# A change to a kernel

A Trainium2 kernel in raw Bass. Each change is traced through the code before it is run; then its result is given, and at the end why.

## The inputs

The reference program's inputs, by name, type and shape:

~~~text
x: float32 [1, 64, 512]
ctx_4096: float32 [1, 6272, 512]
mask_BxSxS2_ff0: float32 [1, 64, 6272]
L0_xattn_wq: float32 [512, 4096]
L0_xattn_wk: float32 [512, 1024]
L0_xattn_wv: float32 [512, 1024]
L0_xattn_wo: float32 [4096, 512]
L0_attn_w1: float32 [512, 512]
L0_attn_w2: float32 [512, 512]
L0_attn_b2: float32 [512]
L0_attn_sparse_mask: float32 [512, 512]
L0_ffn_W_res: float32 [16, 512]
L0_ffn_W_pre: float32 [4, 512]
L0_ffn_W_post: float32 [4, 512]
L0_ffn_H_res_base: float32 [4, 4]
L0_ffn_H_pre_base: float32 [4]
L0_ffn_H_post_base: float32 [4]
L0_ffn_gate: float32 [1]
L0_ffn_W_branch: float32 [128, 128]
~~~

## The kernel

This version passes the check below. Parts that the changes do not touch are left out, as marked.

~~~python
from contextlib import ExitStack
import concourse.bass as bass
from concourse import mybir
F32 = mybir.dt.float32
F32R = mybir.dt.float32r
F16 = mybir.dt.float16
ALU = mybir.AluOpType
ACT = mybir.ActivationFunctionType
AX_X = mybir.AxisListType.X
P = 128
D = 512
DC = D // P
TOK = 64
KEYS = 6272
HQ, HKV, DH = 32, 8, 128
HALF = DH // 2
KT = 7
BK = KT * P
NB = KEYS // BK
KEY_AT = (0, 4 * P, BK)
UNITS = HKV // 2
QC = HQ // HKV * TOK
VPIECES = 4
SCALE = float(DH) ** -0.5
EPS = 1e-5
RMS_EPS = 1.1920929e-07
NS = 4
SINK = 50
INV_TAU = 10.0
SPREAD_MAX = 57.0
SUM_SCALE = 2.0 ** -41
SPREAD_FLOOR = 80.0
assert NB * BK == KEYS and UNITS == 4
def key_piece(i):
    return slice(KEY_AT[i % 2], KEY_AT[i % 2 + 1])
def v_tiles(p):
    return range(2 * p, min(2 * p + 2, KT))
PT_TILES = (range(0, 4), range(4, KT))
LIFT = 32768.0
SC = 2 * DH
STAGED = [p for k in range(HKV) for p in (("wv" if k % 2 else "wk", k // 2), ("wq", 2 * k), ("wq", 2 * k + 1))]
def place_of(n):
    return n if n < 6 else 6 + (n - 6) % 3
def turn_of(n):
    return 1 if n < 6 else (n - 6) // 3 + 1
def halves():
    return slice(0, D // 2), slice(D // 2, D)
def need(eng, sem, value):
    if isinstance(value, int) and value <= 0:
        return
    eng.wait_ge(sem, value)
def perceiver(nc, A):
    with ExitStack() as ctx:
        def sb(name, shape, dt=F32):
            return ctx.enter_context(nc.sbuf_tensor(name, shape, dt))
        def ps(name, shape):
            return ctx.enter_context(nc.psum_tensor(name, shape, F32))
        def sem(name):
            return ctx.enter_context(nc.semaphore(name))
        base = -(-nc.sbuf_base // 32) * 32
        at = [base]
        def region(nbytes):
            here = at[0]
            at[0] += nbytes
            return here
        def place(name, shape, dt, where):
            return nc.alloc_sbuf_tensor_at(name, shape, dt, offset=where)
        R_WK_HI, R_WK_LO, R_WV_HI, R_WV_LO = (region(4 * DC * HKV * DH) for _ in range(4))
        R_CT_HI, R_CT_LO = (region(4 * DC * BK) for _ in range(2))
        R_V = region(4 * 2 * KT * 2 * DH)
        R_S = region(4 * 2 * BK)
        R_PLANES = region(2 * 2 * 2 * BK)
        R_TURNED = region(2 * 2 * KT * QC)
        R_PT = region(4 * 2 * KT * QC)
        R_KT = region(4 * 2 * 2 * BK)
        R_QT = region(4 * 2 * HQ * TOK)
        R_ROPE = region(4 * (3 * BK + 2 * BK))
        R_ACC = region(4 * HKV * QC)
        R_RAW = region(4 * KT * DC * P)
# ... lines 80 to 94 left out
        acc = place("acc", [P, HKV, QC], F32, R_ACC)
        ctx_raw = place("ctx_raw", [P, KT, DC, P], F32, R_RAW)
        STAGE_AT = [R_V, R_V + 4096, R_V + 8192, R_PT, R_PT + 4096, R_PT + 8192, R_RAW, R_RAW + 4096, R_RAW + 8192]
# ... lines 98 to 101 left out
        def both(name, shape, where):
            return place(name, shape, F32, where), place(name + "_lo", shape, F32R, where)
        WO_FIRST = [0, 4, 7, 11, 18, 25, 29, 32]
        WO_PARTS = len(WO_FIRST) - 1
# ... lines 106 to 134 left out
        xnT = sb("xnT", [P, DC, TOK])
        qtab = sb("qtab", [P, 2, TOK])
        bnst = sb("bnst", [TOK, 2, 6])
        mv = sb("mv", [TOK, 4])
        n_run = sb("n_run", [P, 2, 16])
        fac = sb("fac", [P, 16])
        rsum = sb("rsum", [P, 16])
        l_run = sb("l_run", [P, 16])
        l_inv = sb("l_inv", [P, 16])
        wf_sb = sb("wf_sb", [P, DC, 24])
        hb_sb = sb("hb_sb", [TOK, 24])
        gate_sb = sb("gate_sb", [TOK, 1])
        wb_sb = sb("wb_sb", [P, P])
        lg = sb("lg", [TOK, 24])
        zz = sb("zz", [TOK, 16])
        tt = sb("tt", [TOK, 16])
        ee = sb("ee", [TOK, 16])
        uu = sb("uu", [TOK, 4])
        vv = sb("vv", [TOK, 4])
        mx6 = sb("mx6", [TOK, 6])
        mx4 = sb("mx4", [TOK, 4])
        sm4 = sb("sm4", [TOK, 4])
        lns = sb("lns", [TOK, 4])
        sh = sb("sh", [TOK, 24])
        hp = sb("hp", [TOK, 8])
        hres = sb("hres", [TOK, 16])
        hsum = sb("hsum", [TOK, 4])
        kk = sb("kk", [TOK, 16])
        kz = [sb("kz_row", [TOK, NS, 8]), sb("kz_col", [TOK, NS, 8])]
        sq = sb("sq", [TOK, NS, 8])
        sx = sb("sx", [TOK, NS, 8])
        hg = sb("hg", [TOK, 16])
        gg = sb("gg", [TOK, 4])
        zlim = sb("zlim", [TOK, 4])
        sums = sb("sums", [TOK, NS])
        wide = sb("wide", [1, 2])
        wide_flag = sb("wide_flag", [1, 1], mybir.dt.int32)
        xn = place("xn", [TOK, D], F32, R_TURNED)
        b2_sb = place("b2_sb", [TOK, D], F32, R_TURNED + 2048)
        x1 = place("x1", [TOK, D], F32, R_S)
        x2 = place("x2", [TOK, D], F32, R_S + 2048)
        xf = place("xf", [TOK, D], F32, R_S + 4096)
        t0 = place("t0", [TOK, D], F32, R_S + 6144)
        ob = place("ob", [TOK, D], F32, R_S + 8192)
        ybr = place("ybr", [TOK, P], F32, R_S + 10752)
        xpT = place("xpT", [P, TOK], F32, R_S + 11264)
        w_pre, w_post, w_res = (place(name, [TOK, NS, TOK], F32, R_S + 11520 + 4 * NS * TOK * k)
                                for k, name in enumerate(("w_pre", "w_post", "w_res")))
        p_s = ps("p_s", [P, 2, 512])
        p_kv = [ps(f"p_kv{i}", [P, 512]) for i in range(4)]
        p_o = ps("p_o", [P, 512])
        p_f = ps("p_f", [P, 512])
# ... lines 187 to 206 left out
        q_products = sem("q_products")
# ... lines 208 to 220 left out
        factor_ready = sem("factor_ready")
        probs_ready = sem("probs_ready")
        sums_kept = sem("sums_kept")
        plane_hi_ready = sem("plane_hi_ready")
        planes_ready = sem("planes_ready")
        hi_turned = [sem(f"hi_turned{i}") for i in range(2)]
        lo_turned = [sem(f"lo_turned{i}") for i in range(2)]
        b2_loaded = sem("b2_loaded")
        pt_hi_ready = sem("pt_hi_ready")
        pt_lo_ready = sem("pt_lo_ready")
        pv_done = sem("pv_done")
        factor_spread = sem("factor_spread")
        acc_scaled = sem("acc_scaled")
        acc_added = sem("acc_added")
        acc_cleared = sem("acc_cleared")
        dve_step = sem("dve_step")
        act_step = sem("act_step")
        pool_step = sem("pool_step")
        pe_step = sem("pe_step")
        out_stored = sem("out_stored")
        sk_shifted = sem("sk_shifted")
        sk_exp = sem("sk_exp")
# ... lines 243 to 250 left out
        PE_XNT = 1
        PE_Y, PE_X1T, PE_Z, PE_XNT3, PE_LOGITS, PE_WIDE, PE_XPT, PE_BR, PE_BASE, PE_OUT = 6, 7, 8, 10, 11, 12, 13, 14, 15, 16
        DVE_VAR, DVE_XN, DVE_XNT = 6, 7, 8
        DVE_MIX = DVE_XNT
        DVE_LINV = DVE_MIX + 2 + 1
        DVE_MIXED = DVE_LINV + 2
        DVE_VAR2, DVE_XN2, DVE_XNT2 = DVE_MIXED + 6, DVE_MIXED + 7, DVE_MIXED + 8
        DVE_Z = DVE_XNT2 + 1
        DVE_VAR3, DVE_XF = DVE_Z + 1 + 6, DVE_Z + 1 + 7
        DVE_SQ, DVE_XNT3, DVE_MS = DVE_XF + 1, DVE_XF + 2, DVE_XF + 3
        DVE_GATE = DVE_MS + 3
        DVE_LG = DVE_GATE + 1
        DVE_SHIFT = DVE_LG + 3
        DVE_SPREAD = DVE_SHIFT + 1
        DVE_HP = DVE_SPREAD + 3
        DVE_FLAG = DVE_HP + 2
        DVE_HG = DVE_FLAG + 1
        DVE_END = DVE_HG + 3 * NS
        ACT_GELU, ACT_GATE, ACT_K, ACT_HP, ACT_GX, ACT_PRE, ACT_XPT, ACT_POST, ACT_YBR, ACT_RES, ACT_END = 1, 3, 4, 5, 6, 7, 8, 9, 10, 11, 12
# ... lines 270 to 272 left out
        def _(sp):
# ... lines 274 to 287 left out
            def load_rope(b):
                need(sp, k_products, 16 * b)
                sp.dma_start(cos_sb[:, :], A["cosT"][:, bass.ds(b * BK, BK)]).then_inc(rope_loaded, 16)
                sp.dma_start(sin_sb[:, :], A["sinT"][:, bass.ds(b * BK, BK)]).then_inc(rope_loaded, 16)
            def load_ctx(b, t):
                need(sp, ctx_hi_ready, KT * (b - 1) + t + 1)
                need(sp, ctx_lo_ready, KT * (b - 1) + t + 1)
                sp.dma_start(ctx_raw[:, t, :, :],
                             A["ctxT"][:, bass.ds(b * BK + t * P, P)].rearrange("(c p) n -> p c n", p=P)
                             ).then_inc(ctx_loaded[t], 16)
            def turn_probs(h, i):
                for plane, written, read, done in ((0, plane_hi_ready, pt_hi_ready, hi_turned),
                                                   (1, planes_ready, pt_lo_ready, lo_turned)):
                    sp.wait_ge(written, 2 * h + i + 1)
                    need(sp, read, 2 * (h - 1) + i + 1)
                    sp.dma_start_transpose(turned[:, i, plane, :, :], planes[:, i, plane, :]).then_inc(done[i], 16)
            def load_mask(b):
                need(sp, scores_masked, 16 * b)
                for h in range(2):
                    sp.dma_start(mask_sb[h * TOK:(h + 1) * TOK, :], A["mask"][:, bass.ds(b * BK, BK)]
                                 ).then_inc(mask_loaded, 16)
            sp.dma_start(x_sb[0:TOK, :], A["x"]).then_inc(x_loaded, 16)
            sp.dma_start(ident[:, :], A["ident"]).then_inc(ident_loaded, 16)
            load_stage(0)
            load_ctx(0, 0)
            load_ctx(0, 1)
# ... lines 314 to 329 left out
            for h in range(HKV):
                if h + 3 < HKV:
                    for r in range(3):
                        load_stage(3 * (h + 3) + r)
                if h == HKV - 2:
                    load_rope(1)
                if h == HKV - 1:
                    load_mask(1)
                for i in range(2):
                    turn_probs(h, i)
                if h == HKV - 3:
                    sp.wait_ge(w_hi_ready, HKV)
                    sp.wait_ge(w_lo_ready, HKV)
                    sp.wait_ge(q_projected, 2 * HKV)
                    for t in range(KT):
                        load_ctx(1, t)
            def sp_block(b):
                for h in range(HKV):
                    if h == HKV - 2:
                        load_rope(b + 1)
                    if h == HKV - 1:
                        load_mask(b + 1)
                    for i in range(2):
                        turn_probs(HKV * b + h, i)
                    for t in range(2 * h, min(2 * h + 2, KT)):
                        load_ctx(b + 1, t)
            for b in range(1, NB - 1):
                sp_block(b)
            def load_wo(i):
                a, z = WO_FIRST[i], WO_FIRST[i + 1]
                sp.dma_start(wo_raw[i], A["wo"][a * P:z * P, :].rearrange("(h p) n -> p h n", p=P)
                             ).then_inc(wo_loaded[i], 16)
            sp.wait_ge(ctx_hi_ready, KT * NB)
            sp.wait_ge(ctx_lo_ready, KT * NB)
            for h in range(HKV):
                if h == HKV - 1:
                    sp.wait_ge(v_projected, 16 * NB)
                    load_wo(2)
                    load_wo(3)
                for i in range(2):
                    turn_probs(HKV * (NB - 1) + h, i)
                    if (h, i) == (HKV - 1, 0):
                        sp.wait_ge(scores_ready, 16 * NB)
                        load_wo(4)
                if h < 2:
                    load_wo(h)
                elif h == 2:
                    sp.wait_ge(k_projected, 16 * NB - 8)
                    sp.dma_start(w1_sb, A["w1"].rearrange("(c p) n -> p c n", p=P)).then_inc(w12_loaded, 16)
                elif h == 3:
                    sp.dma_start(w2t_sb, A["w2t"].rearrange("(c p) n -> p c n", p=P)).then_inc(w12_loaded, 16)
                elif h == 6:
                    sp.wait_ge(k_projected, 16 * NB)
                    sp.dma_start(smask_sb, A["smask"].rearrange("(c p) n -> p c n", p=P)).then_inc(smask_loaded, 16)
# ... lines 384 to 395 left out
        def split_matmul(out, w_hi, w_lo, x_hi, x_lo, start, stop):
            nc.tensor.matmul(out, w_hi, x_hi, start=start, stop=False)
            nc.tensor.matmul(out, w_hi, x_lo, start=False, stop=False)
            return nc.tensor.matmul(out, w_lo, x_hi, start=False, stop=stop)
        def pe_project_k(pe, b, g, i):
            u = UNITS * b + g
            head = 2 * g + i // 2
            need(pe, v_lo_ready, 4 * (u - 1) + i + 1)
            if i < 2 and g == 0:
                tiles = KT * b + (i + 1) * KT // 2 + 1 - i
                pe.wait_ge(ctx_hi_ready, tiles)
                pe.wait_ge(ctx_lo_ready, tiles)
            if i == 0 and isinstance(b, int) and b == 0:
                pe.wait_ge(w_lo_ready, 2 * g + 1)
            cols = key_piece(i)
            for c in range(DC):
                w = slice(head * DH, (head + 1) * DH)
                last = split_matmul(p_kv[i][:, 0:cols.stop - cols.start], wk_hi[:, c, w], wk_lo[:, c, w],
                                    ct_hi[:, c, cols], ct_lo[:, c, cols], c == 0, c == DC - 1)
            last.then_inc(k_projected, 1)
        def pe_project_v(pe, b, g, i):
            u = UNITS * b + g
            pe.wait_ge(k_products, 4 * u + i + 1)
            if i == 0 and isinstance(b, int) and b == 0:
                pe.wait_ge(w_lo_ready, 2 * g + 2)
            for j, t in enumerate(v_tiles(i)):
                for c in range(DC):
                    k = slice(t * P, (t + 1) * P)
                    w = slice(g * 2 * DH, (g + 1) * 2 * DH)
                    last = split_matmul(p_kv[i][:, j * 2 * DH:(j + 1) * 2 * DH], ct_hi[:, c, k], ct_lo[:, c, k],
                                        wv_hi[:, c, w], wv_lo[:, c, w], c == 0, c == DC - 1)
            last.then_inc(v_projected, 1)
        def pe_project_q(pe, k):
            need(pe, q_products, k)
            for r in range(2):
                n = 3 * k + 1 + r
                pe.wait_ge(stage_loaded[place_of(n)], 16 * turn_of(n))
                for j in range(2):
                    for c in range(DC):
                        last = nc.tensor.matmul(p_f[:, QC + (2 * r + j) * TOK:QC + (2 * r + j + 1) * TOK],
                                                stage[place_of(n)][:, c, j * DH:(j + 1) * DH], xnT[:, c, :],
                                                start=(c == 0), stop=(c == DC - 1))
                last.then_inc(q_projected, 1)
        def pe_scores(pe, b, g, s, i):
            u = UNITS * b + g
            h = 2 * u + s
            if i == 0:
                if isinstance(b, int) and b == 0:
                    pe.wait_ge(q_lo_ready, 2 * g + s + 1)
            need(pe, scores_masked, 2 * h + i)
            q = slice((2 * g + s) * QC + i * P, (2 * g + s) * QC + (i + 1) * P)
            for f in range(2):
                if i == 0:
                    pe.wait_ge(k_lo_ready, 4 * u + 2 * s + f + 1)
                k = key_piece(f)
                last = split_matmul(p_s[:, f, 0:k.stop - k.start], qt_hi[:, q], qt_lo[:, q], kt_hi[:, s, k], kt_lo[:, s, k], True, True)
            last.then_inc(scores_ready, 1)
        def pe_spread(pe, h, s, g, src):
            for i in range(2):
                col = 2 * (2 * g + s) + i
                last = nc.tensor.transpose(p_f[:, i * P:(i + 1) * P], src[:, col:col + 1].to_broadcast([P, P]), ident[:, :])
            last.then_inc(factor_spread, 1)
        def pe_pv(pe, h, s, p, v_count):
            if p == 0:
                pe.wait_ge(pt_hi_ready, 2 * h + 2)
                pe.wait_ge(pt_lo_ready, 2 * h + 2)
                need(pe, acc_added, h)
            pe.wait_ge(v_lo_ready, v_count + 2 * p + 2)
            for t in PT_TILES[p]:
                w = slice(s * DH, (s + 1) * DH)
                last = split_matmul(p_o[:, 0:QC], v_hi[:, t, w], v_lo[:, t, w], pt_hi[:, t, :], pt_lo[:, t, :],
                                    t == 0, t == KT - 1)
            last.then_inc(pv_done, 1)
        def pe_slot(pe, b, g, s, prev=True, last=False):
            u = UNITS * b + g
            h = 2 * u + s
            pg, psn = (g, 0) if s else ((g - 1) % UNITS, 1)
            v_count = 4 * u if s else 4 * (u - 1)
            def fill(i):
                if s == 0:
                    pe_project_v(pe, b, g, i)
                elif g < UNITS - 1:
                    pe_project_k(pe, b, g + 1, i)
                elif not last:
                    pe_project_k(pe, b + 1, 0, i)
                else:
                    pe_mix(pe, i)
            if prev:
                pe.wait_ge(factor_ready, 2 * h)
                need(pe, acc_scaled, h - 1)
                if b == 0:
                    pe.wait_ge(q_products, min(h + 2, HKV))
                pe_spread(pe, h - 1, psn, pg, fac)
            pe_scores(pe, b, g, s, 0)
            fill(0)
            if b == 0 and h + 2 < HKV:
                need(pe, acc_scaled, h)
                pe_project_q(pe, h + 2)
            pe_scores(pe, b, g, s, 1)
            if s == 1:
                fill(1)
            if prev:
                pe_pv(pe, h - 1, psn, 0, v_count)
            fill(1 + s)
            if prev:
                pe_pv(pe, h - 1, psn, 1, v_count)
            for i in range(2 + s, VPIECES):
                if last and (g, s, i) == (UNITS - 1, 1, VPIECES - 1):
# ... lines 504 to 506 left out
        def pe_inverse(pe, k):
            if k < 2:
                pe.wait_ge(dve_step, DVE_LINV)
                pe.wait_ge(scores_masked, 16 * NB)
            else:
                pe.wait_ge(acc_normal, k - 1)
            for i in range(4):
                col = 4 * k + i
                last = nc.tensor.transpose(p_s[:, k % 2, i * P:(i + 1) * P],
                                           l_inv[:, col:col + 1].to_broadcast([P, P]), ident[:, :])
            last.then_inc(inv_spread, 1)
        def pe_mix(pe, i):
            if i == 0:
                pe.wait_ge(w12_loaded, 32)
            pe.wait_ge(v_lo_ready, 16 * NB - 3 + i)
            for c in range(DC):
                last = nc.tensor.matmul(p_kv[i][:, :], w1_sb[:, c, i * P:(i + 1) * P], w2t_sb[:, c, :],
                                        start=(c == 0), stop=(c == DC - 1))
            last.then_inc(pe_step, 1)
        @block.tensor
        def _(pe):
            def keep_awake(n):
                for _ in range(n):
                    nc.tensor.transpose(p_s[:, 0, 0:P], ident[:, :], ident[:, :])
# ... lines 531 to 541 left out
            def pe_block(b, first=False, last=False):
                for g in range(UNITS):
                    for s in range(2):
                        pe_slot(pe, b, g, s, prev=not (first and g == 0 and s == 0), last=last)
# ... lines 546 to 564 left out
            v_count = 16 * NB - 4
            pe.wait_ge(factor_ready, 2 * h + 2)
            pe.wait_ge(acc_scaled, h)
            pe_spread(pe, h, 1, UNITS - 1, fac)
            pe_inverse(pe, 2)
# ... lines 570 to 575 left out
            def transpose_rows(src):
                for c in range(DC):
                    last = nc.tensor.transpose(p_f[:, c * TOK:(c + 1) * TOK], src[:, c * P:(c + 1) * P], ident[0:TOK, 0:TOK])
                last.then_inc(pe_step, 1)
# ... lines 580 to 595 left out
            pe.wait_ge(dve_step, DVE_SPREAD)
            nc.tensor.transpose(p_kv[3][0:1, 0:TOK], zlim[:, 0:1], ident[0:TOK, 0:TOK]).then_inc(pe_step, 1)
            def stream(n):
                return slice(n * P, (n + 1) * P)
# ... lines 600 to 620 left out
        def act_v_hi(act, b, g, i):
            u = UNITS * b + g
            act.wait_ge(v_projected, 4 * u + i + 1)
            need(act, pv_done, 2 * (2 * u - 1) + i // 2 + 1)
            n = len(v_tiles(i)) * 2 * DH
            nc.scalar.activation(v_hi[:, 2 * i:2 * i + len(v_tiles(i)), :].rearrange("p t n -> p (t n)"),
                                 p_kv[i][:, 0:n], ACT.Copy).then_inc(v_hi_ready, 1)
        def act_k_hi(act, b, g, i):
            u = UNITS * b + g
            act.wait_ge(k_rotated, 4 * u + i + 1)
            f = key_piece(i)
            nc.scalar.activation(kt_hi[:, i // 2, f], rc[:, f], ACT.Copy).then_inc(k_hi_ready, 1)
        def act_pt(act, h, i):
            need(act, pv_done, 2 * h)
            if isinstance(h, int) and h == 0:
                act.wait_ge(q_projected, 4)
            q = slice(i * P, (i + 1) * P)
            for plane, dst, ready, landed in ((0, pt_hi, pt_hi_ready, hi_turned), (1, pt_lo, pt_lo_ready, lo_turned)):
                act.wait_ge(landed[i], 16 * (h + 1))
                nc.scalar.activation(dst[:, :, q], turned[:, i, plane, :, :], ACT.Copy, scale=1.0 / LIFT).then_inc(ready, 1)
        def act_exp(act, b, g, s, i):
            n = 2 * (2 * (UNITS * b + g) + s) + i
            col = 2 * (2 * g + s) + i
            c = slice(col, col + 1)
            act.wait_ge(scores_masked, n + 1)
            nc.scalar.activation(fac[:, c], n_run[:, (b + 1) % 2, c], ACT.Exp, bias=n_run[:, b % 2, c], scale=-1.0
                                 ).then_inc(factor_ready, 1)
            nc.scalar.activation(scores[:, i, :], scores[:, i, :], ACT.Exp, bias=n_run[:, b % 2, c], scale=-1.0,
                                 accum_out=rsum[:, c]).then_inc(probs_ready, 1)
        def act_plane(act, b, g, s, i):
            h = 2 * (UNITS * b + g) + s
            act.wait_ge(probs_ready, 2 * h + i + 1)
            need(act, hi_turned[i], 16 * h)
            nc.scalar.activation(planes[:, i, 0, :], scores[:, i, :], ACT.Copy, scale=LIFT).then_inc(plane_hi_ready, 1)
        def act_wo_hi(act, i):
            act.wait_ge(wo_loaded[i], 16)
            if i < 2:
                act.wait_ge(v_projected, 16 * NB - 8)
            elif i < 4:
                act.wait_ge(v_projected, 16 * NB)
            elif i == 4:
                act.wait_ge(scores_ready, 16 * NB)
            else:
                act.wait_ge(pe_step, PE_XNT + VPIECES)
            nc.scalar.activation(wo_hi[i], wo_raw[i], ACT.Copy).then_inc(wo_hi_ready[i], 1)
        def act_acc_hi(act, k):
            act.wait_ge(acc_normal, k + 1)
            if k == 3:
                act.wait_ge(acc_lo_ready, 2)
            for n in range(2 * k, 2 * k + 2):
                nc.scalar.activation(acc2[n][:, :, 0, :], acc[:, n, :].rearrange("p (r t) -> p r t", t=TOK), ACT.Copy
                                     ).then_inc(acc_hi_ready, 1)
        @block.scalar
        def _(act):
            def w_hi(k):
                n = 3 * k
                act.wait_ge(stage_loaded[place_of(n)], 16 * turn_of(n))
                dst = (wv_hi if k % 2 else wk_hi)[:, :, k // 2 * SC:(k // 2 + 1) * SC]
                nc.scalar.activation(dst, stage[place_of(n)][:, :, :], ACT.Copy).then_inc(w_hi_ready, 1)
            def ctx_hi(b, t):
                act.wait_ge(ctx_loaded[t], 16 * (b + 1))
                need(act, v_projected, 16 * (b - 1) + 13 + t // 2)
                nc.scalar.activation(ct_hi[:, :, t * P:(t + 1) * P], ctx_raw[:, t, :, :], ACT.Copy).then_inc(ctx_hi_ready, 1)
            def q_hi(k):
                act.wait_ge(q_rotated, k + 1)
                nc.scalar.activation(qt_hi[:, k * QC:(k + 1) * QC], rq[:, :], ACT.Copy).then_inc(q_hi_ready, 1)
            w_hi(0)
            for t in range(KT):
# ... lines 689 to 694 left out
            q_hi(1)
            def act_slot(b, g, s, prev=True, last=False):
                h = 2 * (UNITS * b + g) + s
                def keys(i):
                    if g < UNITS - 1:
                        act_k_hi(act, b, g + 1, i)
                    elif not last:
                        act_k_hi(act, b + 1, 0, i)
                def split_ctx(at, *tiles):
                    if (g, s) == (UNITS - 1, at) and not last:
                        for t in tiles:
                            ctx_hi(b + 1, t)
# ... lines 707 to 745 left out
            def act_block(b, first=False, last=False):
                for g in range(UNITS):
                    for s in range(2):
                        act_slot(b, g, s, prev=not (first and g == 0 and s == 0), last=last)
# ... lines 750 to 764 left out
            act.wait_ge(dve_step, DVE_SHIFT)
            nc.scalar.activation(kk[:, :], sh[:, 0:16], ACT.Exp, scale=INV_TAU).then_inc(act_step, 1)
            nc.scalar.activation(hp[:, :], sh[:, 16:24], ACT.Exp).then_inc(act_step, 1)
            act.wait_ge(sk_cleared, 4)
            for r, order in ((1, "j i"), (0, "i j")):
                nc.scalar.activation(kz[r][:, :, 0:7:2], sh[:, 0:16].rearrange(f"p (i j) -> p {order}", j=NS), ACT.Exp,
                                     scale=INV_TAU).then_inc(kz_ready, 1)
            def diagonals(dst, weights):
                for n in range(NS):
                    last = nc.scalar.activation(dst[:, n, :], ident[0:TOK, 0:TOK], ACT.Copy, scale=weights[:, n:n + 1])
                last.then_inc(act_step, 1)
# ... lines 776 to 779 left out
            act.wait_ge(pe_step, PE_XPT)
            nc.scalar.activation(xpT[:, :], p_f[:, 0:TOK], ACT.Copy).then_inc(act_step, 1)
            diagonals(w_post, hp[:, NS:2 * NS])
            act.wait_ge(pe_step, PE_BR)
# ... lines 784 to 786 left out
            with act.If(again == 1):
                with act.Fori(0, SINK) as it:
                    for r in range(2):
                        act.wait_ge(sk_shifted, 2 * it + r + 1)
                        nc.scalar.activation(ee[:, :], tt[:, :], ACT.Exp).then_inc(sk_exp, 1)
                        act.wait_ge(sk_summed, 2 * it + r + 1)
                        nc.scalar.activation(lns[:, :], sm4[:, :], ACT.Ln).then_inc(sk_ln, 1)
                act.wait_ge(sk_shifted, 2 * SINK + 1)
                nc.scalar.activation(hres[:, :], tt[:, :], ACT.Exp).then_inc(sk_exp, 1)
            act.wait_ge(dve_step, DVE_HG)
            diagonals(w_res, hg[:, 3 * NS:4 * NS])
# ... lines 798 to 800 left out
        def _(pool):
            def w_lo(k):
                n = 3 * k
                cols = slice(k // 2 * SC, (k // 2 + 1) * SC)
                hi, lo = (wv_hi, wv_lo) if k % 2 else (wk_hi, wk_lo)
                pool.wait_ge(stage_loaded[place_of(n)], 16 * turn_of(n))
                pool.wait_ge(w_hi_ready, k + 1)
                nc.gpsimd.tensor_tensor(lo[:, :, cols], stage[place_of(n)][:, :, :], hi[:, :, cols].bitcast(F32),
                                        ALU.subtract).then_inc(w_lo_ready, 1)
            def rotate_q(k):
                pool.wait_ge(q_products, k + 1)
                nc.gpsimd.tensor_tensor(rq[:, :], rq[:, :], rqs[:, :], ALU.add).then_inc(q_rotated, 1)
                pool.wait_ge(q_rotated, k + 1)
                pool.wait_ge(q_hi_ready, k + 1)
                cols = slice(k * QC, (k + 1) * QC)
                nc.gpsimd.tensor_tensor(qt_lo[:, cols], rq[:, :], qt_hi[:, cols].bitcast(F32), ALU.subtract
                                        ).then_inc(q_lo_ready, 1)
            def rotate(b, g, i):
                u = UNITS * b + g
                pool.wait_ge(k_products, 4 * u + i + 1)
                f = key_piece(i)
                nc.gpsimd.tensor_tensor(rc[:, f], rc[:, f], rs[:, f], ALU.add
                                        ).then_inc(k_rotated, 1)
                pool.wait_ge(k_rotated, 4 * u + i + 1)
                pool.wait_ge(k_hi_ready, 4 * u + i + 1)
                nc.gpsimd.tensor_tensor(kt_lo[:, i // 2, f], rc[:, f], kt_hi[:, i // 2, f].bitcast(F32),
                                        ALU.subtract).then_inc(k_lo_ready, 1)
# ... lines 828 to 839 left out
            def wo_low(i):
                pool.wait_ge(wo_hi_ready[i], 1)
                nc.gpsimd.tensor_tensor(wo_lo[i], wo_raw[i], wo_hi[i].bitcast(F32), ALU.subtract).then_inc(wo_lo_ready[i], 1)
# ... lines 843 to 868 left out
        def _(dve):
            count = [0]
            def step(ins, expect=None, wait=True):
                count[0] += 1
                ins.then_inc(dve_step, 1)
                if wait:
                    dve.wait_ge(dve_step, count[0])
                assert expect is None or expect == count[0], (expect, count[0])
            def half_stats(src, k, half):
                step(nc.vector.bn_stats(bnst[:, k, :], src[:, half]))
            def layer_stats(var_at):
                step(nc.vector.bn_aggr(mv[:, 0:2], bnst[:, :, :]))
                step(nc.vector.tensor_scalar(mv[:, 1:2], mv[:, 1:2], EPS, None, ALU.add), var_at)
            def normalise(dst, src, pool_at, at):
                dve.wait_ge(pool_step, pool_at)
                step(nc.vector.tensor_scalar(dst[:, :], src[:, :], mv[:, 0:1], mv[:, 2:3], ALU.subtract, ALU.mult), at)
            def ctx_lo(b, t):
                dve.wait_ge(ctx_hi_ready, KT * b + t + 1)
                dve.wait_ge(ctx_loaded[t], 16 * (b + 1))
                k = slice(t * P, (t + 1) * P)
                nc.vector.tensor_tensor(ct_lo[:, :, k], ctx_raw[:, t, :, :], ct_hi[:, :, k].bitcast(F32), ALU.subtract
                                        ).then_inc(ctx_lo_ready, 1)
            def q_rope(k):
# ... lines 892 to 895 left out
                def heads(x):
                    return x.rearrange("p (h t) -> p h t", t=TOK)
                for dst, frm, tab in ((rq, slice(0, P), 0), (rqs, slice(0, HALF), 1), (rqs, slice(HALF, P), 1)):
                    src = frm if tab == 0 else slice(HALF - frm.start, P + HALF - frm.stop)
                    last = nc.vector.tensor_tensor(heads(dst[frm, :]), heads(p_f[src, QC:2 * QC]),
                                                   qtab[src, tab:tab + 1, :].to_broadcast([frm.stop - frm.start, 4, TOK]),
                                                   ALU.mult)
                last.then_inc(q_products, 1)
            def k_rope(b, g, i):
                u = UNITS * b + g
# ... lines 906 to 916 left out
            def v_low(b, g, i):
                u = UNITS * b + g
                dve.wait_ge(v_hi_ready, 4 * u + i + 1)
                n = len(v_tiles(i))
                tiles = slice(2 * i, 2 * i + n)
                nc.vector.tensor_tensor(v_lo[:, tiles, :].rearrange("p t n -> p (t n)"), p_kv[i][:, 0:n * 2 * DH],
                                        v_hi[:, tiles, :].bitcast(F32).rearrange("p t n -> p (t n)"), ALU.subtract
                                        ).then_inc(v_lo_ready, 1)
            def plane_low(b, g, s, i):
                h = 2 * (UNITS * b + g) + s
                dve.wait_ge(plane_hi_ready, 2 * h + i + 1)
                need(dve, lo_turned[i], 16 * h)
                nc.vector.scalar_tensor_tensor(out=planes[:, i, 1, :], in0=scores[:, i, :], scalar=LIFT,
                                               in1=planes[:, i, 0, :], op0=ALU.mult, op1=ALU.subtract
                                               ).then_inc(planes_ready, 1)
            def mask_scores(b, g, s, i):
                h = 2 * (UNITS * b + g) + s
                n = 2 * h + i
                col = 2 * (2 * g + s) + i
                c = slice(col, col + 1)
                dve.wait_ge(scores_ready, n + 1)
                if i == 0:
                    if g == 0 and s == 0:
                        dve.wait_ge(mask_loaded, 32 * (b + 1))
                    need(dve, scores_masked, 2 * h)
                need(dve, planes_ready, 2 * (h - 1) + i + 1)
                nc.vector.tensor_tensor_reduce(out=scores[:, i, :],
                                               in0=p_s[:, :, :].rearrange("p f n -> p (f n)")[:, 0:BK], in1=mask_sb[:, :],
                                               scale=-1.0, scalar=n_run[:, (b + 1) % 2, c], op0=ALU.add, op1=ALU.min,
                                               accum_out=n_run[:, b % 2, c]).then_inc(scores_masked, 1)
            def keep_sums(h, g, s):
                dve.wait_ge(probs_ready, 2 * h + 2)
                dve.wait_ge(factor_ready, 2 * h + 2)
                need(dve, sums_kept, 2 * h)
                for i in range(2):
                    c = slice(2 * (2 * g + s) + i, 2 * (2 * g + s) + i + 1)
                    nc.vector.scalar_tensor_tensor(out=l_run[:, c], in0=l_run[:, c], scalar=fac[:, c], in1=rsum[:, c],
                                                   op0=ALU.mult, op1=ALU.add).then_inc(sums_kept, 1)
            def acc_scale(h, head):
                dve.wait_ge(factor_spread, h + 1)
                need(dve, acc_added, h)
                nc.vector.tensor_tensor(acc[:, head, :], acc[:, head, :], p_f[:, 0:QC], ALU.mult).then_inc(acc_scaled, 1)
            def acc_add(h, head):
                dve.wait_ge(pv_done, 2 * h + 2)
                dve.wait_ge(acc_scaled, h + 1)
                nc.vector.tensor_tensor(acc[:, head, :], acc[:, head, :], p_o[:, 0:QC], ALU.add).then_inc(acc_added, 1)
            for x in (*kz, sq):
                nc.vector.memset(x[:, :, :].rearrange("p i j -> p (i j)"), 0.0).then_inc(sk_cleared, 1)
            dve.wait_ge(sk_cleared, 3)
            nc.vector.memset(sq[:, :, 7], SUM_SCALE).then_inc(sk_cleared, 1)
            step(nc.vector.memset(n_run[:, 1, :], 3.0e38), wait=False)
            step(nc.vector.memset(l_run[:, :], 0.0), wait=False)
            nc.vector.memset(acc[:, :, :].rearrange("p h n -> p (h n)"), 0.0).then_inc(acc_cleared, 1)
            dve.wait_ge(x_loaded, 16)
            for k, half in enumerate(halves()):
# ... lines 972 to 987 left out
            def wo_low(i):
                dve.wait_ge(wo_hi_ready[i], 1)
                nc.vector.tensor_tensor(wo_lo[i], wo_raw[i], wo_hi[i].bitcast(F32), ALU.subtract).then_inc(wo_lo_ready[i], 1)
            def acc_normalise(k):
                dve.wait_ge(inv_spread, k + 1)
                dve.wait_ge(acc_added, min(8 * (NB - 1) + 2 * k + 2, 8 * NB))
                nc.vector.tensor_tensor(acc[:, 2 * k:2 * k + 2, :], acc[:, 2 * k:2 * k + 2, :],
                                        p_s[:, k % 2, :].rearrange("p (h n) -> p h n", h=2), ALU.mult).then_inc(acc_normal, 1)
            def acc_low(k):
                for n in range(2 * k, 2 * k + 2):
                    dve.wait_ge(acc_hi_ready, n + 1)
                    nc.vector.tensor_tensor(acc2[n][:, :, 1, :], acc[:, n, :].rearrange("p (r t) -> p r t", t=TOK),
                                            acc2[n][:, :, 0, :].bitcast(F32), ALU.subtract).then_inc(acc_lo_ready, 1)
            def dve_slot(b, g, s, prev=True, last=False):
                h = 2 * (UNITS * b + g) + s
                ph = (2 * g + s - 1) % HKV
                def fill(i):
                    if s == 0:
                        v_low(b, g, i)
                    elif g < UNITS - 1:
                        k_rope(b, g + 1, i)
                    elif not last:
                        k_rope(b + 1, 0, i)
                    else:
                        dve.wait_ge(pe_step, PE_XNT + i + 1)
                        if i == 0:
                            dve.wait_ge(smask_loaded, 16)
                        step(nc.vector.tensor_tensor(mixw[:, i, :], p_kv[i][:, :], smask_sb[:, i, :], ALU.mult))
                def split_ctx(at, *tiles):
                    if (g, s) == (UNITS - 1, at) and not last:
                        for t in tiles:
                            ctx_lo(b + 1, t)
                if prev:
                    acc_scale(h - 1, ph)
                mask_scores(b, g, s, 0)
                if s == 1:
                    v_low(b, g, 3)
                split_ctx(1, 6)
                if s == 0:
                    if prev:
                        k_rope(b, g, 3)
                    plane_low(b, g, s, 0)
                    mask_scores(b, g, s, 1)
# ... lines 1031 to 1038 left out
                    q_rope(h + 2)
                keep_sums(h, g, s)
                if last and (g, s) == (UNITS - 1, 1):
                    dve.wait_ge(sums_kept, 2 * h + 2)
                    step(nc.vector.reciprocal(l_inv[:, :], l_run[:, :]), DVE_LINV)
                    wo_low(2)
                if s == 0:
                    fill(1)
                    if prev:
                        acc_add(h - 1, ph)
                    split_ctx(0, 0, 1, 2, 3)
                    fill(2)
                    split_ctx(0, 4, 5)
                else:
                    fill(2)
                    acc_add(h - 1, ph)
                    if last and g == UNITS - 1:
                        acc_normalise(0)
                        acc_normalise(1)
                        acc_low(0)
                        acc_low(1)
                        fill(3)
            def dve_block(b, first=False, last=False):
                for g in range(UNITS):
                    for s in range(2):
                        dve_slot(b, g, s, prev=not (first and g == 0 and s == 0), last=last)
# ... lines 1065 to 1100 left out
            step(nc.vector.tensor_tensor_reduce(out=t0[:, :], in0=xf[:, :], in1=xf[:, :], scale=1.0, scalar=0.0,
                                                op0=ALU.mult, op1=ALU.add, accum_out=mv[:, 0:1]), DVE_SQ, wait=False)
            dve.wait_ge(pe_step, PE_XNT3)
            step(nc.vector.tensor_copy(xnT[:, :, :].rearrange("p c n -> p (c n)"), p_f[:, 0:DC * TOK]), DVE_XNT3,
# ... lines 1105 to 1115 left out
            def fours(x):
                return x.rearrange("p (k n) -> p k n", n=4)
# ... lines 1118 to 1122 left out
            dve.wait_ge(dve_step, DVE_SHIFT)
            step(nc.vector.tensor_reduce(zlim[:, 0:1], sh[:, 0:16], AX_X, ALU.min), DVE_SPREAD, wait=False)
            def rows_of(x, order):
                return x[:, :].rearrange(f"p (i j) -> p {order}", j=NS)
            def inner(x):
                return x[:, :].unsqueeze(1).to_broadcast([TOK, NS, NS])
            def outer(x):
                return x[:, :].unsqueeze(2).to_broadcast([TOK, NS, NS])
            HALVES = (("i j", vv, uu), ("j i", uu, vv))
            def flat(x):
                return x[:, :, :].rearrange("p i j -> p (i j)")
            def sink_scan(r):
                nc.vector.tensor_tensor_scan(flat(sx), flat(sq), flat(kz[r]), 0.0, ALU.mult, ALU.add).then_inc(sk_linear, 1)
            def sink_quotients():
                def to_rows(n):
                    return sx[:, n:n + NS - 1, 7].unsqueeze(1).to_broadcast([TOK, NS, NS - 1])
                nc.vector.tensor_copy(sq[:, :, 2:7:2], to_rows(1)).then_inc(sk_linear, 1)
                nc.vector.reciprocal(sq[:, :, 1:7:2], to_rows(0)).then_inc(sk_linear, 1)
            def sink_weigh(r):
                nc.vector.tensor_tensor(rows_of(tt, "i j"), rows_of(kk, HALVES[r][0]), inner(HALVES[r][1]), ALU.mult
                                        ).then_inc(sk_linear, 1)
            def sink_sum(src):
                nc.vector.tensor_reduce(sums[:, :], rows_of(src, "i j"), AX_X, ALU.add).then_inc(sk_linear, 1)
            dve.wait_ge(act_step, ACT_K)
            nc.vector.tensor_reduce(sx[:, :, 7], rows_of(kk, "i j"), AX_X, ALU.add).then_inc(sk_linear, 1)
            dve.wait_ge(act_step, ACT_HP)
            step(nc.vector.tensor_reduce(hsum[:, 0:2], fours(hp[:, :]), AX_X, ALU.add), wait=False)
            dve.wait_ge(sk_linear, 1)
            sink_quotients()
            dve.wait_ge(dve_step, DVE_HP - 2)
            step(nc.vector.reciprocal(hsum[:, 2:4], hsum[:, 0:2]), wait=False)
            dve.wait_ge(kz_ready, 1)
            dve.wait_ge(sk_linear, 3)
            sink_scan(1)
            dve.wait_ge(dve_step, DVE_HP - 1)
            step(nc.vector.tensor_tensor(fours(hp[:, :]), fours(hp[:, :]), hsum[:, 2:4].unsqueeze(2).to_broadcast([TOK, 2, 4]),
                                         ALU.mult), DVE_HP, wait=False)
            dve.wait_ge(sk_linear, 4)
            sink_quotients()
# ... lines 1162 to 1172 left out
            done = 6 * SINK - 5
            nc.vector.reciprocal(uu[:, :], sx[:, :, 7]).then_inc(sk_linear, 1)
            dve.wait_ge(sk_linear, done + 1)
            sink_weigh(1)
            dve.wait_ge(sk_linear, done + 2)
            sink_sum(tt)
            dve.wait_ge(sk_linear, done + 3)
            nc.vector.reciprocal(vv[:, :], sums[:, :]).then_inc(sk_linear, 1)
            dve.wait_ge(sk_linear, done + 4)
            nc.vector.tensor_tensor(rows_of(hres, "j i"), rows_of(tt, "i j"), outer(vv), ALU.mult).then_inc(sk_linear, 1)
            dve.wait_ge(sk_linear, done + 5)
            with dve.If(again == 1):
                t_in = rows_of(tt, "i j")
                e_in = rows_of(ee, "i j")
                nc.vector.memset(vv[:, :], 0.0).then_inc(sk_state, 1)
                nc.vector.tensor_scalar(zz[:, :], lg[:, 0:16], INV_TAU, None, ALU.mult).then_inc(sk_state, 1)
                with dve.Fori(0, SINK) as it:
                    for r, (order, other, mine) in enumerate(HALVES):
                        done = 8 * it + 4 * r + 2
                        dve.wait_ge(sk_state, done)
                        nc.vector.tensor_tensor(t_in, rows_of(zz, order), inner(other), ALU.add).then_inc(sk_state, 1)
                        dve.wait_ge(sk_state, done + 1)
                        nc.vector.tensor_reduce(mx4[:, :], t_in, AX_X, ALU.max).then_inc(sk_state, 1)
                        dve.wait_ge(sk_state, done + 2)
                        nc.vector.tensor_tensor(t_in, t_in, outer(mx4), ALU.subtract).then_inc(sk_shifted, 1)
                        dve.wait_ge(sk_exp, 2 * it + r + 1)
                        nc.vector.tensor_reduce(sm4[:, :], e_in, AX_X, ALU.add).then_inc(sk_summed, 1)
                        dve.wait_ge(sk_ln, 2 * it + r + 1)
                        nc.vector.tensor_tensor(mine[:, :], lns[:, :], mx4[:, :], ALU.add).then_inc(sk_state, 1)
                        dve.wait_ge(sk_state, done + 3)
                        nc.vector.tensor_scalar(mine[:, :], mine[:, :], -1.0, None, ALU.mult).then_inc(sk_state, 1)
                dve.wait_ge(sk_state, 8 * SINK + 2)
                nc.vector.tensor_tensor(t_in, rows_of(zz, "i j"), inner(vv), ALU.add).then_inc(sk_state, 1)
                dve.wait_ge(sk_state, 8 * SINK + 3)
                nc.vector.tensor_tensor(t_in, t_in, outer(uu), ALU.add).then_inc(sk_shifted, 1)
                dve.wait_ge(sk_exp, 2 * SINK + 1)
            step(nc.vector.tensor_scalar(hg[:, :], hres[:, :], gg[:, 2:3], None, ALU.mult), DVE_HG)
            dve.wait_ge(pe_step, PE_BASE)
            for j in range(NS):
                for i in range(NS - 1):
# ... lines 1213 to 1215 left out
                    step(nc.vector.scalar_tensor_tensor(out=o, in0=xf[:, j * P:(j + 1) * P],
                                                        scalar=hg[:, NS * i + j:NS * i + j + 1],
                                                        in1=o if j else p_kv[0][0:TOK, i * P:(i + 1) * P], op0=ALU.mult, op1=ALU.add), wait=False)
            assert count[0] == DVE_END, (count[0], DVE_END)
def rope_tables():
    import numpy as np
    inv = (np.float32(1.0) / np.power(np.float32(10000.0), np.arange(0, DH, 2, dtype=np.float32) / np.float32(DH))).astype(np.float32)
    ang = (np.arange(KEYS, dtype=np.float32)[:, None] * inv[None, :]).astype(np.float64)
    return np.cos(ang).astype(np.float32), np.sin(ang).astype(np.float32)
def kernel(x, ctx_4096, mask_BxSxS2_ff0, L0_xattn_wq, L0_xattn_wk, L0_xattn_wv, L0_xattn_wo, L0_attn_w1, L0_attn_w2,
# ... lines 1226 to 1249 left out
    A = {k: nc.dram_tensor(f"in_{k}", v.shape, mybir.dt.from_np(v.dtype), kind="ExternalInput").ap()
         for k, v in arrays.items()}
    A["out"] = nc.dram_tensor("out_x", (TOK, D), F32, kind="ExternalOutput").ap()
# ... lines 1253 to 1256 left out
~~~

## The check

Each version is built for the chip and then run in the instruction-level simulator with its race detector on. The run must end, and the outputs must be finite and agree with the reference within bounds. A version can fail by a data race, a semaphore race, a deadlock, NaN or inf, wrong values, a read of memory that it has not written, or a refusal by the build. The simulator fills memory that was never written with NaN and refuses most reads of bytes that still belong to an earlier tile.

## Change 1, to the kernel above

~~~diff
--- before.py
+++ after.py
@@ -141,36 +141,43 @@
         rsum = sb("rsum", [P, 16])
         l_run = sb("l_run", [P, 16])
         l_inv = sb("l_inv", [P, 16])
+        fac_row = nc.dram_tensor("fac_row", (2, QC), F32).ap()
+        fac_all = sb("fac_all", [P, QC])
         wf_sb = sb("wf_sb", [P, DC, 24])
         hb_sb = sb("hb_sb", [TOK, 24])
         gate_sb = sb("gate_sb", [TOK, 1])
         wb_sb = sb("wb_sb", [P, P])
-        lg = sb("lg", [TOK, 24])
-        zz = sb("zz", [TOK, 16])
-        tt = sb("tt", [TOK, 16])
-        ee = sb("ee", [TOK, 16])
-        uu = sb("uu", [TOK, 4])
-        vv = sb("vv", [TOK, 4])
-        mx6 = sb("mx6", [TOK, 6])
-        mx4 = sb("mx4", [TOK, 4])
-        sm4 = sb("sm4", [TOK, 4])
-        lns = sb("lns", [TOK, 4])
-        sh = sb("sh", [TOK, 24])
-        hp = sb("hp", [TOK, 8])
-        hres = sb("hres", [TOK, 16])
-        hsum = sb("hsum", [TOK, 4])
-        kk = sb("kk", [TOK, 16])
         kz = [sb("kz_row", [TOK, NS, 8]), sb("kz_col", [TOK, NS, 8])]
         sq = sb("sq", [TOK, NS, 8])
         sx = sb("sx", [TOK, NS, 8])
-        hg = sb("hg", [TOK, 16])
         gg = sb("gg", [TOK, 4])
-        zlim = sb("zlim", [TOK, 4])
-        sums = sb("sums", [TOK, NS])
         wide = sb("wide", [1, 2])
         wide_flag = sb("wide_flag", [1, 1], mybir.dt.int32)
         xn = place("xn", [TOK, D], F32, R_TURNED)
         b2_sb = place("b2_sb", [TOK, D], F32, R_TURNED + 2048)
+        late_at = R_TURNED + 4096
+        def late(name, n):
+            nonlocal late_at
+            late_at += 128
+            return place(name, [TOK, n], F32, late_at - 128)
+        lg = late("lg", 24)
+        zz = late("zz", 16)
+        tt = late("tt", 16)
+        ee = late("ee", 16)
+        uu = late("uu", 4)
+        vv = late("vv", 4)
+        mx6 = late("mx6", 6)
+        mx4 = late("mx4", 4)
+        sm4 = late("sm4", 4)
+        lns = late("lns", 4)
+        sh = late("sh", 24)
+        hp = late("hp", 8)
+        hres = late("hres", 16)
+        hsum = late("hsum", 4)
+        kk = late("kk", 16)
+        hg = late("hg", 16)
+        zlim = late("zlim", 4)
+        sums = late("sums", NS)
         x1 = place("x1", [TOK, D], F32, R_S)
         x2 = place("x2", [TOK, D], F32, R_S + 2048)
         xf = place("xf", [TOK, D], F32, R_S + 4096)
@@ -230,6 +237,8 @@
         pt_lo_ready = sem("pt_lo_ready")
         pv_done = sem("pv_done")
         factor_spread = sem("factor_spread")
+        row_written = sem("row_written")
+        row_spread = sem("row_spread")
         acc_scaled = sem("acc_scaled")
         acc_added = sem("acc_added")
         acc_cleared = sem("acc_cleared")
@@ -301,6 +310,15 @@
                     sp.wait_ge(written, 2 * h + i + 1)
                     need(sp, read, 2 * (h - 1) + i + 1)
                     sp.dma_start_transpose(turned[:, i, plane, :, :], planes[:, i, plane, :]).then_inc(done[i], 16)
+            def row_of_factors(h):
+                c = 2 * (h % HKV)
+                sp.wait_ge(factor_ready, 2 * h + 2)
+                need(sp, row_spread, 16 * (h - 1))
+                sp.dma_start(fac_row[h % 2, :].rearrange("(i p) -> p i", p=P), fac[:, c:c + 2]).then_inc(row_written, 16)
+            def spread_factors(h):
+                sp.wait_ge(row_written, 16 * (h + 1))
+                need(sp, acc_scaled, h)
+                sp.dma_start(fac_all[:, :], fac_row[h % 2:h % 2 + 1, :].to_broadcast([P, QC])).then_inc(row_spread, 16)
             def load_mask(b):
                 need(sp, scores_masked, 16 * b)
                 for h in range(2):
@@ -337,6 +355,8 @@
                     load_mask(1)
                 for i in range(2):
                     turn_probs(h, i)
+                row_of_factors(h)
+                spread_factors(h)
                 if h == HKV - 3:
                     sp.wait_ge(w_hi_ready, HKV)
                     sp.wait_ge(w_lo_ready, HKV)
@@ -351,8 +371,10 @@
                         load_mask(b + 1)
                     for i in range(2):
                         turn_probs(HKV * b + h, i)
+                    row_of_factors(HKV * b + h)
                     for t in range(2 * h, min(2 * h + 2, KT)):
                         load_ctx(b + 1, t)
+                    spread_factors(HKV * b + h)
             for b in range(1, NB - 1):
                 sp_block(b)
             def load_wo(i):
@@ -371,6 +393,9 @@
                     if (h, i) == (HKV - 1, 0):
                         sp.wait_ge(scores_ready, 16 * NB)
                         load_wo(4)
+                if h < HKV - 1:
+                    row_of_factors(HKV * (NB - 1) + h)
+                    spread_factors(HKV * (NB - 1) + h)
                 if h < 2:
                     load_wo(h)
                 elif h == 2:
@@ -480,12 +505,6 @@
                     pe_project_k(pe, b + 1, 0, i)
                 else:
                     pe_mix(pe, i)
-            if prev:
-                pe.wait_ge(factor_ready, 2 * h)
-                need(pe, acc_scaled, h - 1)
-                if b == 0:
-                    pe.wait_ge(q_products, min(h + 2, HKV))
-                pe_spread(pe, h - 1, psn, pg, fac)
             pe_scores(pe, b, g, s, 0)
             fill(0)
             if b == 0 and h + 2 < HKV:
@@ -643,6 +662,7 @@
             col = 2 * (2 * g + s) + i
             c = slice(col, col + 1)
             act.wait_ge(scores_masked, n + 1)
+            need(act, row_written, 16 * (n // 2 - HKV + 1))
             nc.scalar.activation(fac[:, c], n_run[:, (b + 1) % 2, c], ACT.Exp, bias=n_run[:, b % 2, c], scale=-1.0
                                  ).then_inc(factor_ready, 1)
             nc.scalar.activation(scores[:, i, :], scores[:, i, :], ACT.Exp, bias=n_run[:, b % 2, c], scale=-1.0,
@@ -953,9 +973,14 @@
                     nc.vector.scalar_tensor_tensor(out=l_run[:, c], in0=l_run[:, c], scalar=fac[:, c], in1=rsum[:, c],
                                                    op0=ALU.mult, op1=ALU.add).then_inc(sums_kept, 1)
             def acc_scale(h, head):
-                dve.wait_ge(factor_spread, h + 1)
                 need(dve, acc_added, h)
-                nc.vector.tensor_tensor(acc[:, head, :], acc[:, head, :], p_f[:, 0:QC], ALU.mult).then_inc(acc_scaled, 1)
+                if h == HKV * NB - 1:
+                    dve.wait_ge(factor_spread, 1)
+                    factors = p_f[:, 0:QC]
+                else:
+                    dve.wait_ge(row_spread, 16 * (h + 1))
+                    factors = fac_all[:, :]
+                nc.vector.tensor_tensor(acc[:, head, :], acc[:, head, :], factors, ALU.mult).then_inc(acc_scaled, 1)
             def acc_add(h, head):
                 dve.wait_ge(pv_done, 2 * h + 2)
                 dve.wait_ge(acc_scaled, h + 1)
@@ -1017,8 +1042,6 @@
                     if (g, s) == (UNITS - 1, at) and not last:
                         for t in tiles:
                             ctx_lo(b + 1, t)
-                if prev:
-                    acc_scale(h - 1, ph)
                 mask_scores(b, g, s, 0)
                 if s == 1:
                     v_low(b, g, 3)
@@ -1045,12 +1068,14 @@
                 if s == 0:
                     fill(1)
                     if prev:
+                        acc_scale(h - 1, ph)
                         acc_add(h - 1, ph)
                     split_ctx(0, 0, 1, 2, 3)
                     fill(2)
                     split_ctx(0, 4, 5)
                 else:
                     fill(2)
+                    acc_scale(h - 1, ph)
                     acc_add(h - 1, ph)
                     if last and g == UNITS - 1:
                         acc_normalise(0)
~~~

### Trace

1. Hunks in order.
 - Tiles: adds DRAM `fac_row` (2 x 256 F32) and SBUF `fac_all` [128, 256]. Eighteen small tiles move into `R_TURNED + 4096` at 128-byte steps.
 - Semaphores: adds `row_written` and `row_spread`.
 - SP: adds `row_of_factors` (SBUF `fac` to DRAM) and `spread_factors` (DRAM broadcast to `fac_all`), called per head in the first block, in `sp_block`, and in the last block for all heads but the last.
 - PE: `pe_slot` loses its leading block, namely waits on `factor_ready`, `acc_scaled` and `q_products`, then `pe_spread` into `p_f[:, 0:256]`.
 - ACT: `act_exp` gains a wait on `row_written` before rewriting `fac`.
 - DVE: `acc_scale` reads `fac_all`, or `p_f` for the last head. In `dve_slot` its call moves from the slot's start to just before `acc_add`.

2. Moved tiles. `R_TURNED` has 2*2*7*256 = 7168 bytes. The eighteen tiles take 4096 + 18*128 = 6400, so they fit. The widest, `lg` and `sh`, need 96 of 128 bytes, so no two overlap. `xn` covers 0..2047 and `b2_sb` 2048..4095, so neither meets them. The moved tiles' users in the printed lines (`lg`, `sh`, `kk`, `hp` and the rest) all belong to the tail after the last block. The early memsets touch `kz`, `sq`, `n_run`, `l_run` and `acc`, none of which moved. The last reader of `turned` is `act_pt` for the last head, whose `pt_*_ready` precedes `pv_done` and then `acc_add`. The first write of `lg` is in omitted lines, so its exact wait is not visible.

3. Space. `fac_all` adds 1024 bytes per partition. The removed tiles return 896 if each is padded to 32 bytes. The growth is about 128 bytes, and the total cannot be formed from the printed lines.

4. Row DMAs. Is `fac_row` ordered between write and read? `spread_factors(h)` has `sp.wait_ge(row_written, 16 * (h + 1))`. Each head adds one 16, and the next row DMA is issued only after this wait, so increments of different heads never mix. Reuse of row h % 2 waits for `row_spread` at 16*(h-1), so the reader of row h-2 has finished. The Trainium skill's DMA page says the full increment of 16 means the data has landed, which these waits use. The 4-byte strided store costs one descriptor per element, 256 in all, which is slow but far below the stated limit.

5. `fac_all` and `fac` reuse. The write for head h waits `need(sp, acc_scaled, h)`, which means `acc_scale(h-1)` has read the old factors. `acc_scale(h)` waits `row_spread` at 16*(h+1). The ACT rewrite of a `fac` column one block later waits `row_written` at 16*(h-7), so the store of head h-8 is complete. These close.

6. Last head. `pe_spread(pe, h, 1, UNITS - 1, fac)` after the blocks is now the only increment of `factor_spread`, so the value is 1, matching `dve.wait_ge(factor_spread, 1)`. SP skips the last head with `h < HKV - 1`, so no row is produced there and none is awaited.

7. Waits that went with the removed PE block. `pe_spread` no longer writes `p_f[:, 0:QC]` per slot, so the waits protecting that write have no remaining purpose inside the slot. `pe_project_q` keeps its own `need(pe, q_products, k)` for columns `QC:2*QC`. What remains in the slot, untouched by the diff, is:
 `if b == 0 and h + 2 < HKV: need(pe, acc_scaled, h); pe_project_q(pe, h + 2)`.
 It stands between `pe_scores(pe, b, g, s, 0)` with `fill(0)` and `pe_scores(pe, b, g, s, 1)`. Can DVE still supply `acc_scaled >= h` at that point, now that the call has moved?

8. Slot h = 0, block 0: `need(pe, acc_scaled, 0)` returns without a wait. PE issues scores 0 and 1, so `scores_ready` reaches 2. With `prev` false, DVE masks both halves. `acc_scale` is not called here, because in the `s == 0` branch it is under `if prev`. `acc_scaled` is 0 at the end.

9. Slot h = 1 (g = 0, s = 1), PE side:
 - `pe_scores(..., 0)` raises `scores_ready` to 3, after `scores_masked` 2 and the K pieces.
 - `fill(0)` is `pe_project_k(pe, 0, 1, 0)`, waiting `v_lo_ready` 1, which DVE slot 0 supplies.
 - 1 + 2 = 3 < 8, so `need(pe, acc_scaled, 1)` waits.
 - Only after it come `pe_project_q(pe, 3)` and `pe_scores(..., 1)`, which would raise `scores_ready` to 4.

10. Slot h = 1, DVE side, in program order: `mask_scores(b, g, s, 0)`, `v_low(b, g, 3)`, some omitted lines, `keep_sums(1, 0, 1)`, then in the `else` branch `fill(2)`, `acc_scale(0, ph)`, `acc_add(0, ph)`. `acc_scale(0)` is what makes `acc_scaled` 1. Before the change it stood first in the slot and needed only `factor_spread` 1, which PE gave at the start of its own slot.

11. Could DVE pass `keep_sums` without the second score half? It has `dve.wait_ge(probs_ready, 2 * h + 2)`, which is 4. The fourth `probs_ready` comes from `act_exp` with n = 3, which waits `scores_masked` 4. That is incremented by `mask_scores` with i = 1, which waits `scores_ready` 4. PE issues that fourth increment only after `acc_scaled` 1. The omitted lines of `dve_slot` may hold the i = 1 mask call, but wherever it sits, the `keep_sums` wait is ahead of `acc_scale`.

12. Could the wait be met from elsewhere? The only printed increment of `acc_scaled` is in `acc_scale`, and the diff removes the early call and adds the late ones. SP cannot help: `spread_factors(0)` fills `fac_all`, but the DVE instruction that would read it is never reached. The skill's overview says each engine has its own instruction stream and synchronises through semaphores. PE cannot run its later score matmuls past its blocked wait, and the skill calls VectorE's queue strict FIFO. The cycle PE (`acc_scaled` 1) -> DVE (`probs_ready` 4) -> ACT (`scores_masked` 4) -> DVE's mask (`scores_ready` 4) -> PE is closed.

13. Weighing. The new DMA chain, the reuse of `fac` and `fac_all` and the aliasing show no printed fault; the omitted lines around `lg` leave a small doubt. The stall does not depend on timing: it occurs in the second slot of the first block on every schedule, before any output exists. A build objection to the strided DRAM pattern would come earlier, but no printed line supports one. Forecast: the kernel hangs in slot h = 1, with PE waiting for `acc_scaled` 1 and DVE for the second half's scores or probabilities.

Verdict before the run: it deadlocks (chance of passing: 3 in 100).

### Result

The version was refused by the build.

~~~text
ValueError: Your last dimension for fac_row ap.ap=[[1, 128], [128, 2]] isn't contiguous! This results in O(n) DMAs for 1 element each. Fix or silence with `dma_start(..., allow_slow_non_contiguous=True)` or `with nc.allow_non_contiguous_dma(reason=...)`, which add [1, 1] padding
  line 1278, in kernel: perceiver(nc, A)
  line 281, in perceiver: @block.sync
  line 358, in _: row_of_factors(h)
  line 317, in row_of_factors: sp.dma_start(fac_row[h % 2, :].rearrange("(i p) -> p i", p=P), fac[:, c:c + 2]).then_inc(row_written, 16)
~~~

## Trying a fix

The build refuses the DRAM destination in `row_of_factors`. `"(i p) -> p i"` makes it `[[1, 128], [128, 2]]`: 128 partitions step 1, and the two columns of `fac`, the last dimension, step 128. In this raw Bass kernel the last dimension must be contiguous unless the call, or an enclosing `nc.allow_non_contiguous_dma`, allows it. Storing in (p i) order gives steps 2 and 1, and the broadcast stays contiguous; `acc_scale` must then undo the interleaving, since `acc` keeps column i * 128 + p. Reordering on the DVE side keeps the DRAM path and both DMAs. The build stopped ahead of the cycle of steps 9 to 12: `need(pe, acc_scaled, h)` before `pe_project_q` guarded reads of `p_f[:, 0:QC]` that slots no longer make. It has to go too; `q_products` still guards `QC:2*QC`.

~~~diff
--- before.py
+++ after.py
@@ -315,5 +315,5 @@
                 sp.wait_ge(factor_ready, 2 * h + 2)
                 need(sp, row_spread, 16 * (h - 1))
-                sp.dma_start(fac_row[h % 2, :].rearrange("(i p) -> p i", p=P), fac[:, c:c + 2]).then_inc(row_written, 16)
+                sp.dma_start(fac_row[h % 2, :].rearrange("(p i) -> p i", p=P), fac[:, c:c + 2]).then_inc(row_written, 16)
             def spread_factors(h):
                 sp.wait_ge(row_written, 16 * (h + 1))
@@ -509,5 +509,4 @@
             fill(0)
             if b == 0 and h + 2 < HKV:
-                need(pe, acc_scaled, h)
                 pe_project_q(pe, h + 2)
             pe_scores(pe, b, g, s, 1)
@@ -977,9 +976,10 @@
                 if h == HKV * NB - 1:
                     dve.wait_ge(factor_spread, 1)
-                    factors = p_f[:, 0:QC]
+                    factors = p_f[:, 0:QC].rearrange("p (i q) -> p i q", q=P)
                 else:
                     dve.wait_ge(row_spread, 16 * (h + 1))
-                    factors = fac_all[:, :]
-                nc.vector.tensor_tensor(acc[:, head, :], acc[:, head, :], factors, ALU.mult).then_inc(acc_scaled, 1)
+                    factors = fac_all[:, :].rearrange("p (q i) -> p i q", q=P)
+                rows = acc[:, head, :].rearrange("p (i q) -> p i q", q=P)
+                nc.vector.tensor_tensor(rows, rows, factors, ALU.mult).then_inc(acc_scaled, 1)
             def acc_add(h, head):
                 dve.wait_ge(pv_done, 2 * h + 2)
~~~

Both DRAM patterns end in step 1, and the DVE view restores the column order. Without the PE wait, slot 1 issues its fourth score increment, so DVE reaches `acc_scale(0)`. SP's `spread_factors(h)` waits only for work of DVE slot h, whose factors came from the previous iteration, so no new cycle appears. All allocations preceded the refused line, so space is likely fine. The risks are left-out users of the moved tiles and of the region behind `b2_sb`. Chance of passing: 77 in 100.

The patched version passed the check.

The run confirms that the build accepts the new pattern and that the check ends with right values; it was not run on a chip, and no run tested removing the PE wait alone. The patch cures both faults; `acc_scale` now reads `fac_all` with a step of two elements. The forecast's "waits only for work of DVE slot h" is false: `spread_factors(h)` also waits for `row_written`. Moving `acc_scale` back to the slot's start would also break the cycle, giving up its late place.

## Why change 1 failed

The rule that decides the case comes from the message: in raw Bass, as here, the builder refuses a DMA whose last dimension is not contiguous unless the call, or an enclosing `nc.allow_non_contiguous_dma`, allows it. The Trainium skill's DMA page says that such a dimension lowers to one descriptor per element and should be rearranged. Before the change the factors went through PE transposes into `p_f`, with no DMA.

The second rule: an engine must not wait for an increment that another engine can give only after later work of the waiting engine. The early `acc_scale` call had kept this.

On a chip. The build refuses this version, so no program exists and nothing reaches a chip.

The trace in hindsight. Step 4 met the faulty line and passed it: "The 4-byte strided store costs one descriptor per element, 256 in all, which is slow but far below the stated limit". It tested only the limit of 65,535 descriptors per engine and took slow to be legal. Step 13 raised a build objection and dropped it because "no printed line supports one". The rearrange with `p=P` on a 256-element row shows the 128-element step, and the DMA page's rule on a strided last dim marked it as the access to doubt. So the statement of step 13 that the new DMA chain shows no printed fault was false too.

The cycle in steps 8 to 12 follows from the printed lines, but it was never run, since the build stopped first. The patched version does not have it, because the wait is gone. The forecast ranked this stall first, though a refusal by the build precedes any stall.

To carry over. When a change to a raw Bass kernel adds a DMA with a rearranged access pattern, write out its [step, count] pairs and check that the last dimension is contiguous (here step 1), because the builder refuses a non-contiguous one there unless the call, or an enclosing `nc.allow_non_contiguous_dma`, allows it. If the layout of the intermediate row then changes, check that its reader's view changes with it.
